# A change to a kernel

A Trainium2 kernel in raw Bass. Each change is traced through the code before it is run; then its result is given, and at the end why.

## The inputs

The reference program's inputs, by name, type and shape:

~~~text
x: float32 [12500, 64]
src: int32 [212500]
dst: int32 [212500]
edge_attr_16: float32 [212500, 16]
L0_gnn_enc_W: float32 [64, 64]
L0_gnn_enc_b: float32 [64]
L0_gnn_msg_W1: float32 [3, 144, 64]
L0_gnn_msg_b1: float32 [3, 64]
L0_gnn_msg_W2: float32 [3, 64, 64]
L0_gnn_msg_b2: float32 [3, 64]
L0_gnn_gru_Wih: float32 [3, 64, 192]
L0_gnn_gru_Whh: float32 [3, 64, 192]
L0_gnn_gru_bih: float32 [3, 192]
L0_gnn_gru_bhh: float32 [3, 192]
L0_gnn_ro_W1: float32 [64, 64]
L0_gnn_ro_b1: float32 [64]
L0_gnn_ro_W2: float32 [64, 64]
L0_gnn_ro_b2: float32 [64]
~~~

## The kernel

This version passes the check below. Parts that the changes do not touch are left out, as marked.

~~~python
import concourse.bass as bass
from concourse import mybir
from contextlib import ExitStack
F32 = mybir.dt.float32
BF16 = mybir.dt.bfloat16
I32 = mybir.dt.int32
U32 = mybir.dt.uint32
U8 = mybir.dt.uint8
ALU = mybir.AluOpType
ACT = mybir.ActivationFunctionType
AX = mybir.AxisListType
LAYERS = 3
HID = 64
EDGE_DIM = 16
NODES = 12500
EDGES = 212500
EDGE_TILES = 8
STEP = EDGE_TILES * 128
STEPS = -(-EDGES // STEP)
WINDOW = 96
KEDGE = WINDOW + 1 + EDGE_DIM
GROUP = 4
GROUPS = STEPS // GROUP
BLOCKS = 2
RUN = EDGE_TILES // BLOCKS
PAIR = 2 * HID
HOT = WINDOW + 2
# ... lines 28 to 32 left out
LOOPS = STEPS // LOOP_STEPS
CHUNK = 468
CPART = CHUNK // 4
CHUNKS = -(-NODES // CHUNK)
LOOPED = CHUNKS - 1
HALF = LOOP_STEPS // 2
NPAD = CHUNKS * CHUNK
NWIN = NPAD + WINDOW
# ... lines 41 to 43 left out
NLAST = (CHUNKS - 1) * CHUNK + LAST_PARTS * 4
END_PARTS = 96
END = NLAST - 2 * END_PARTS
SPANS = [(c * CHUNK, CHUNK // 4, 4) for c in range(CHUNKS - 1)] + [((CHUNKS - 1) * CHUNK, (END - (CHUNKS - 1) * CHUNK) // 4, 4), (END, END_PARTS, 2)]
FAST_CHUNKS = len(SPANS)
# ... lines 49 to 51 left out
GATHER_SLOTS = LOOP_STEPS
# ... lines 53 to 58 left out
ROW_SLOTS = 7
# ... lines 60 to 63 left out
AHEAD_OF = 5
PIECE = (128 - SP_ROWS) // PIECES
SINGLE_SEMS = 4
SINGLES = GROUPS - 1
# ... lines 68 to 74 stand in the diff
GRU_OPS = 6
NORM_OPS = 9
EPS = 1e-5
def build(nc, io):
    with ExitStack() as ctx:
        def sb(name, shape, dt=F32):
            return ctx.enter_context(nc.sbuf_tensor(name, shape, dt))
        def sem(name):
            return ctx.enter_context(nc.semaphore(name))
        p_tab = [nc.dram_tensor(f"p_tab{l}", [NPAD, HID], F32).ap() for l in range(LAYERS)]
        q_tab = [nc.dram_tensor(f"q_tab{l}", [NWIN, HID], F32).ap() for l in range(LAYERS)]
# ... lines 86 to 100 left out
        enc_w1 = sb("enc_w1", [128, 2, 2 * HID])
# ... lines 102 to 104 left out
        w2t_b2 = sb("w2t_b2", [HID, LAYERS, 2 * HID + HID + 1])
        wih = sb("wih", [HID, LAYERS, 3 * HID])
        gate_w = sb("gate_w", [128, LAYERS, 4 * HID])
        sum_w = sb("sum_w", [128, LAYERS, 4 * HID])
        count_w = sb("count_w", [HID + 1, LAYERS, 3 * HID])
# ... lines 110 to 121 left out
        dst_i = sb("dst_i", [128, STEPS, EDGE_TILES], I32)
# ... lines 123 to 136 left out
        flags = sb("flags", [1, 2], I32)
# ... lines 138 to 141 left out
        sums = sb("sums", [128, NWIN + 4])
        x_halves = sums[:, 0:ENC_PAIRS * CHUNK]
        idx_all = sb("idx_all", [128, STEPS, EDGE_TILES], U32)
# ... lines 145 to 151 stand in the diff
        pick = [sb(f"pick{s}", [128, STEP]) for s in range(2)]
        hot_rows = [pick[s][:, 0:GROUP * 128] for s in range(2)]
        windows_sb = sb("windows_sb", [128, GROUP, BLOCKS * PAIR])
        spare = [pick[s][:, GROUP * 128:STEP] for s in range(2)]
        windows_of = [windows_sb[:, s, :] for s in range(GROUP)] + [
            spare[s // 2][:, s % 2 * BLOCKS * PAIR:(s % 2 + 1) * BLOCKS * PAIR] for s in range(GROUP)]
        hot_t_all = windows_sb[:].rearrange("p s f -> p (s f)").bitcast(BF16)
        hot_t = [hot_t_all[:, s * EDGE_TILES * WINDOW:(s + 1) * EDGE_TILES * WINDOW].rearrange("p (g n) -> p g n", n=WINDOW) for s in range(2)]
        source = sb("source", [128, LAYERS, 2, HID])
        zr = sb("zr", [128, CHUNK])
# ... lines 162 to 164 left out
        raw_nodes = zr[0:GROUPS, 0:128].bitcast(I32)
        offsets = p_src[ROW_SLOTS].rearrange("p t f -> p (t f)")[0:GROUPS, 0:128].bitcast(I32)
        first_i = both[0:STEPS // 2, 0:2 * BLOCKS * 128].bitcast(I32)
# ... lines 168 to 171 left out
        folds = sb("folds", [128, BLOCKS, PAIR])
        counts_all = sb("counts", [128, 2 * CHUNK], BF16)
        counts = [counts_all[:, s * GROUP * BLOCKS * 34:(s + 1) * GROUP * BLOCKS * 34].rearrange("p (b c) -> p b c", c=34) for s in range(2)]
        chunk = counts_all[:].bitcast(F32)[:, 0:CHUNK]
        chunk_sum = sb("chunk_sum", [128, CHUNK])
        n_hi = sb("n_hi", [128, CHUNK])
        zdiff = sb("zdiff", [128, CHUNK])
        h_next = sb("h_next", [128, CHUNK])
        spots = zdiff[0:STEPS // 2, 0:2 * STEPS].rearrange("p (k s) -> p k s", k=2)
# ... lines 181 to 188 stand in the diff
        yc = sb("yc", [CPART, 4, HID])
        ysq = sb("ysq", [CPART, 4, HID])
        ysum = sb("ysum", [CPART, 4])
        ymean = sb("ymean", [CPART, 4])
        vsum = sb("vsum", [CPART, 4])
        veps = sb("veps", [CPART, 4])
        sd = sb("sd", [CPART, 4])
        rstd = sb("rstd", [CPART, 4])
        y_out = sb("y_out", [CPART, 4, HID])
        bank = [ctx.enter_context(nc.psum_tensor(f"bank{i}", [128, 512], F32)) for i in range(5)]
        iota_ps = bank[0][:, 0:WINDOW]
        sum_ps = bank[1]
        zr_ps, n_ps, pq_ps = bank[2], bank[3], bank[4]
        work_ps = ctx.enter_context(nc.psum_tensor("work_ps", [128, 3 * EDGE_TILES * HID], F32))
# ... lines 203 to 214 left out
        dst_in = sem("dst_in")
        steps_in = sem("steps_in")
        weights_in = sem("weights_in")
# ... lines 218 to 220 left out
        setup = sem("setup")
        vw_ps = sem("vw_ps")
        vw_sb = sem("vw_sb")
# ... lines 224 to 226 left out
        sums_clear = sem("sums_clear")
# ... lines 228 to 232 left out
        idx_all_in = sem("idx_all_in")
        first_in = sem("first_in")
# ... lines 235 to 255 left out
        enc_in = sem("enc_in")
        x_in = [sem(f"x_in{q}") for q in range(len(X_PIECES))]
        w1_ps = sem("w1_ps")
# ... lines 259 to 265 stand in the diff
        gathered = [sem(f"gathered{s}") for s in range(GATHER_SLOTS)]
        nodes_raw = sem("nodes_raw")
        offsets_made = sem("offsets_made")
# ... lines 269 to 307 left out
            return (k - s) * (each // slots) + each
        def cols(c):
            return bass.ds(c * CHUNK, CHUNK)
# ... lines 311 to 321 stand in the diff
        def settle(eng):
            eng.sem_inc(pace, 1)
        def load_flags(eng):
            eng.wait_ge(windows, 1)
            return (eng.value_load(flags[0:1, 0:1], min_val=1, max_val=MAX_PASSES),
                    eng.value_load(flags[0:1, 1:2], min_val=0, max_val=STEPS + MAX_PASSES))
        def run_slow(eng, l, passes, lead=None, front=None, back=None, trail=None, chunk_begin=None,
                     chunk_stage=None, end_pass=None, end_passes=None):
            k0 = 0 if l == 0 else passes * (l * STEPS)
            last = k0 + passes * STEPS - 1
# ... lines 332 to 366 left out
        def gathers_of(m):
            return LAST_TILES if m == STEPS - 1 else EDGE_TILES - has_singles(m)
        def has_singles(m):
            return m % GROUP == GROUP - 1 and m // GROUP < SINGLES
        def single_rows(eng, kind, l, m, first, n, landed):
            k = l * STEPS + m
            table = p_tab[l].bitcast(U8).rearrange("n b -> (n b)")
# ... lines 374 to 407 left out
        def span_rows(table, c):
            at, p, each = SPANS[c]
            return table[at:at + p * each].rearrange("(p j) f -> p j f", j=each)
        def nodes_of(c):
            return slice(SPANS[c][0], SPANS[c][0] + wide(c))
        def results_of(c):
            return (bank[0] if c == LOOPS else n_ps)[0:SPANS[c][1], 0:SPANS[c][2] * HID]
        def group_bases(eng, kind, g):
            return nc.values_load_multi_w_load_instructions(
                base_i[0:1, GROUP * g:GROUP * (g + 1)], engines=(kind,), min_val=0, max_val=NODES,
                skip_runtime_bounds_check_because="base_i is a destination, at most NODES")[1]
        def parts(c):
            return LAST_PARTS if isinstance(c, int) and c == CHUNKS - 1 else CPART
# ... lines 421 to 427 stand in the diff
        @block.sync
        def _(sp):
            sp.dma_start(enc_wt[HID:128], io["enc_wt"]).then_inc(enc_in, 16)
            sp.dma_start(w1_nodes[HID:128], io["w1_nodes"]).then_inc(enc_in, 16)
# ... lines 432 to 448 stand in the diff
                             first_rel.rearrange("r (s b p) -> r s b p", s=2, b=BLOCKS)[:, :, b]).then_inc(rel_stored, 16)
            sp.wait_ge(zeroed, 1)
            sp.dma_start(q_tab[0][NPAD:NWIN, :], zeros[0:WINDOW, 0:HID]).then_inc(zero_rows, 16)
            for l in range(1, LAYERS):
                sp.dma_start(q_tab[l][NLAST:NWIN, :].rearrange("(p j) f -> p j f", j=2),
                             zeros[0:(NWIN - NLAST) // 2, 0:2 * HID].rearrange("p (j f) -> p j f", j=2)).then_inc(zero_rows, 16)
            passes, slow = load_flags(sp)
            def lead(l, m, k, g, s):
                if s % HALF == 0:
# ... lines 458 to 460 left out
                    sp.dma_start(idx[h][:], io["src"][:, bass.ds(m, HALF), :]).then_inc(idx_in[h], 16)
            def front(l, m, k, g, s):
# ... lines 463 to 467 left out
                sp.dma_start(pick[s][WINDOW + 1:KEDGE, :].rearrange("f (t p) -> f t p", p=128),
                             io["edge_s"][bass.ds(m, 1)].rearrange("o (t f) p -> f (o t) p", f=EDGE_DIM)).then_inc(edge_in[s], 16)
                base = sp.value_load(base_i[0:1, bass.ds(m, 1)], min_val=0, max_val=NODES)
                sp.dma_start(source[0:WINDOW, l, s, :], q_tab[l][bass.ds(base, WINDOW), :]).then_inc(edge_in[s], 16)
# ... lines 472 to 480 left out
            def chunk_stage(l, j, c, last):
                if l == LAYERS - 1 and j == 2:
                    sp.wait_ge(norm, c * NORM_OPS + 1)
                    settle(sp)
                    sp.dma_start(x_rows[0:parts(c)], chunk_rows(io["x_pad"], c, parts(c))).then_inc(xr_in, 16)
# ... lines 486 to 502 left out
            def shift_counts(c):
                sp.wait_ge(kept, last_of(0, c) + 1)
                first = max(SPANS[c][0], 1)
# ... lines 506 to 550 left out
        def _(pool):
# ... lines 552 to 563 left out
            pool.dma_start(enc_w[HID:128, :], io["enc_W"]).then_inc(weights_in, 16)
            pool.dma_start(enc_b[HID:128, :], io["enc_b"]).then_inc(weights_in, 16)
            pool.dma_start(w2t_b2[:], io["w2t_b2"]).then_inc(weights_in, 16)
            pool.dma_start(wih[:], io["wih"]).then_inc(weights_in, 16)
            pool.dma_start(bias_zr[:], io["bih"][0:128, :]).then_inc(weights_in, 16)
            pool.dma_start(bias_hzr[:], io["bhh"][0:128, :]).then_inc(weights_in, 16)
            pool.dma_start(bias_in[:], io["bih"][128:192, :]).then_inc(weights_in, 16)
            pool.dma_start(bias_hn[HID:128, :], io["bhh"][128:192, :]).then_inc(weights_in, 16)
            pool.dma_start(ro_w1[HID:128, :], io["ro_W1"]).then_inc(weights_in, 16)
            pool.dma_start(ro_b1[:], io["ro_b1"]).then_inc(weights_in, 16)
            pool.dma_start(ro_w2b[:], io["ro_w2b"]).then_inc(weights_in, 16)
            for s in range(2):
                pool.dma_start(source[WINDOW:KEDGE, :, s, :], io["w1_edge"]).then_inc(weights_in, 16)
            pool.dma_start(w1_edges[:], io["w1_edges"]).then_inc(weights_in, 16)
            pool.wait_ge(setup, 1)
            pool.dma_start(gate_w[HID:128, :, 0:2 * HID], io["whh"][:, :, 0:2 * HID]).then_inc(weights_in, 16)
            pool.dma_start(gate_w[HID:128, :, 3 * HID:4 * HID], io["whh"][:, :, 2 * HID:3 * HID]).then_inc(weights_in, 16)
            pool.wait_ge(consts, 2)
            ones = (pick[0][WINDOW:128, :], msg[0][:], pick[1][WINDOW:128, :], msg[1][:], hid[HID:HID + 1, :])
            for n, rows in enumerate(ones):
                if n:
# ... lines 585 to 590 stand in the diff
                if s % HALF == 0:
                    pool.wait_ge(idx_in[h], arrivals(k, s, 16, LOOP_STEPS))
                pool.wait_ge(added, slot_free(k, GATHER_SLOTS))
                settle(pool)
                short = isinstance(m, int) and m == STEPS - 1
                for t in range(LAST_TILES if short else EDGE_TILES):
                    rows = LAST_ROWS if short and t == LAST_TILES - 1 else 128
                    pool.indirect_dma_start(
                        out=p_src[s][0:rows, t, :], out_offset=None, in_=p_tab[l][0:NODES, :],
                        in_offset=bass.IndirectOffsetOnAxis(ap=idx[h][0:rows, s % HALF, t:t + 1], axis=0)).then_inc(gathered[s], 16)
            def end_pass(l, w, k):
                pool.wait_ge(added, done(k))
                settle(pool)
                each = 16 * EDGE_TILES * STEPS // GATHER_SLOTS
                pool.inc_swdge_sem(gathered, [each] * (GATHER_SLOTS - 1) + [each - SHORT], mode="sub")
                pool.sem_inc(pass_read, 1)
# ... lines 607 to 614 stand in the diff
                        for t in range(gathers_of(m)):
                            rows = LAST_ROWS if m == STEPS - 1 and t == LAST_TILES - 1 else 128
                            pool.indirect_dma_start(
# ... lines 618 to 623 stand in the diff
        @block.tensor
        def _(pe):
            pe.wait_ge(enc_in, 32)
# ... lines 627 to 658 stand in the diff
            for t in range(2):
                last = nc.tensor.matmul(n_ps[0:WINDOW + 1, 0:HID], enc_b_last[HID:128, :], w1_nodes[HID:128, 0, t * HID:(t + 1) * HID],
                                        start=(t == 0), stop=(t == 1))
            last.then_inc(enc_bias_ps, 1)
            pe.wait_ge(enc_bias, 2)
            passes, slow = load_flags(pe)
            def lead(l, m, k, g, s):
# ... lines 666 to 668 left out
                for g in range(EDGE_TILES):
                    last = nc.tensor.transpose(hott_ps[0:WINDOW, g * 128:(g + 1) * 128], hot_t[s][:, g, :], ident[:])
                last.then_inc(flipped, 1)
            def front(l, m, k, g, s):
# ... lines 673 to 676 left out
                for g in range(EDGE_TILES):
                    last = nc.tensor.matmul(pre_ps[s][:, g, :], pick[s][0:KEDGE, g * 128:(g + 1) * 128],
                                            source[0:KEDGE, l, s, :], start=True, stop=True)
                last.then_inc(combined, 1)
            def back(l, m, k, g, s):
# ... lines 682 to 685 left out
                for g in range(EDGE_TILES):
                    last = nc.tensor.matmul(sum_ps[0:HID + 1, 0:WINDOW], msg[s][:, g, :], hot[s][:, g, :],
                                            start=(g == 0), stop=(g == EDGE_TILES - 1))
                last.then_inc(scattered, 1)
# ... lines 690 to 740 left out
            def spread_step(k):
# ... lines 742 to 747 left out
                for b in range(BLOCKS):
                    last = nc.tensor.matmul(fold_ps, folds[:, b, :], hot_all[n % 2][:, s * BLOCKS + b, 1:WINDOW + 1],
# ... lines 750 to 770 left out
            def fast_chunk(l, c, j):
                n, w, here, (_, p, each) = nth(l, c), wide(c), nodes_of(c), SPANS[c]
                if j == 0:
# ... lines 774 to 777 left out
                    if l == 0:
                        first, end = here.start, NLAST if c == LOOPS else here.stop
# ... lines 780 to 824 left out
            with pe.Else():
# ... lines 826 to 830 left out
                pe.wait_ge(vw_sb, LAYERS + 1)
                for l in range(LAYERS):
                    if l == LAYERS - 1:
                        pe.wait_ge(staged, CHUNKS * l + 1)
                    run_slow(pe, l, passes, lead, front, back, None, chunk_begin, chunk_stage)
        @block.scalar
        def _(act):
            act.wait_ge(w1_ps, 1)
            act.wait_ge(zeroed, 2)
            for h in range(2):
# ... lines 841 to 860 stand in the diff
            def lead(l, m, k, g, s):
                s = s % 2
                act.wait_ge(flipped, done(k))
                act.wait_ge(combined, slot_free(k))
                nc.scalar.copy(pick[s][0:WINDOW, :], hott_ps[0:WINDOW, :]).then_inc(pick_ready, 1)
# ... lines 866 to 870 left out
            def chunk_begin(l, c):
                n, w = before(l, c), 4 * parts(c)
                act.wait_ge(gru, n * GRU_OPS + 1)
                if l:
                    act.wait_ge(h_kept, CHUNKS * l + 1)
                settle(act)
                nc.scalar.copy(chunk[HID:128, 0:w], state[HID:128, bass.ds(c * CHUNK, w)]).then_inc(chunk_h_in, 1)
            def chunk_stage(l, j, c, last):
                n, w = before(l, c), 4 * parts(c)
                if j == 0:
                    act.wait_ge(summed, done(last))
                    settle(act)
                    nc.scalar.copy(chunk_sum[0:HID + 1, 0:w], sums[0:HID + 1, bass.ds(c * CHUNK, w)]).then_inc(chunk_in, 1)
                if j == 1:
                    act.wait_ge(gates_ps, n + 1)
                    nc.scalar.activation(zr[:, 0:w], zr_ps[:, 0:w], ACT.Sigmoid, bias=bias_zr[:, l:l + 1]).then_inc(zr_ready, 1)
# ... lines 887 to 889 left out
                if j == 3 and l < LAYERS - 1:
                    act.wait_ge(gru, GRU_OPS * (n + 1) + 1)
                    settle(act)
                    nc.scalar.copy(state[HID:128, bass.ds(c * CHUNK, w)], h_next[HID:128, 0:w]).then_inc(h_kept, 1)
                if j == 4 and l < LAYERS - 1:
                    act.wait_ge(projected, n + 2)
                    act.wait_ge(stored[0], stored_before(l, c))
                    nc.scalar.copy(stage[0:parts(c)].rearrange("p t j f -> p j t f"), pq_view(pq_ps, parts(c))).then_inc(staged, 1)
                    act.wait_ge(staged, n + 2)
                    act.dma_start(chunk_rows(p_tab[l + 1], c, parts(c)), stage[0:parts(c), 0]).then_inc(stored[0], 16)
                    act.dma_start(chunk_rows(q_tab[l + 1][0:NPAD, :], c, parts(c)), stage[0:parts(c), 1]).then_inc(stored[0], 16)
                if j == 4 and l == LAYERS - 1:
                    act.wait_ge(hid_ps, c + 2)
                    act.wait_ge(norm, c * NORM_OPS + 1)
                    nc.scalar.activation(hid[0:HID, 0:w], zr_ps[0:HID, 0:w], ACT.Relu, bias=ro_b1[:]).then_inc(hid_ready, 1)
# ... lines 905 to 907 left out
                if j == 7 and l == LAYERS - 1:
# ... lines 909 to 914 left out
                    else:
                        act.dma_start(chunk_rows(io["out"][0:(CHUNKS - 1) * CHUNK, :], c), y_out[:]).then_inc(out_done, 16)
            def fast_chunk(l, c, j):
                n, w, (at, p, each) = nth(l, c), wide(c), SPANS[c]
                if j == 0:
                    act.wait_ge(kept, last_of(l, c) + 1)
                    nc.scalar.copy(chunk_sum[0:HID, 0:w], sums[0:HID, at + 1:at + 1 + w])
                    nc.scalar.copy(chunk_sum[HID:128, 0:w], sums[HID:128, at:at + w]).then_inc(chunk_in, 1)
                if j == 1:
                    act.wait_ge(gates_ps, n + 1)
                    nc.scalar.activation(zr[:, 0:w], zr_ps[:, 0:w], ACT.Sigmoid, bias=bias_zr[:, l:l + 1]).then_inc(zr_ready, 1)
                if j == 2:
                    act.wait_ge(gru, GRU_OPS * n + 3)
# ... lines 928 to 934 stand in the diff
                    act.dma_start(span_rows(p_tab[l + 1], c), stage[0:p, 0, 0:each]).then_inc(stored[0], 16)
                    act.dma_start(span_rows(q_tab[l + 1], c), stage[0:p, 1, 0:each]).then_inc(stored[0], 16)
                if j == 4 and l == LAYERS - 1:
                    act.wait_ge(hid_ps, c + 1)
                    nc.scalar.activation(hid[0:HID, 0:w], zr_ps[0:HID, 0:w], ACT.Relu, bias=ro_b1[:]).then_inc(hid_ready, 1)
# ... lines 940 to 942 left out
                if j == 7 and l == LAYERS - 1:
                    act.wait_ge(norm, (c + 1) * NORM_OPS)
                    if c == FAST_CHUNKS - 1:
# ... lines 946 to 950 left out
                    else:
                        act.dma_start(span_rows(io["out"], c), y_out[0:p, 0:each]).then_inc(out_done, 16)
            def windows_ahead(l, n, g):
                bases = group_bases(act, mybir.EngineType.Activation, g)
                for j in range(GROUP):
                    here = q_tab[l][bass.ds(bases[j] + AHEAD, REACH), :]
                    pairs = bass.AP(here.tensor, here.offset, [[HID, REACH], [1, PAIR]])
                    act.dma_start(windows_of[GROUP * (n % 2) + j][REACH:ROWS, PAIR:2 * PAIR], pairs).then_inc(ahead_in[n % 2], 16)
            with act.If(slow == 0):
                act.wait_ge(enc_bias, 2)
                for l in range(LAYERS):
# ... lines 962 to 966 left out
                    for at, n in ((windows_sb[:].rearrange("p s f -> p (s f)"), 2 * GROUP), (spare[0], GROUP), (spare[1], GROUP)):
                        act.dma_start(at[ROWS:ROWS + 1, :].rearrange("o (n f) -> o n f", f=PAIR), row.to_broadcast([1, n, PAIR])).then_inc(bias_rows, 16)
# ... lines 969 to 984 left out
                act.wait_ge(out_done, 16 * (FAST_CHUNKS + 1))
            with act.Else():
# ... lines 987 to 991 left out
                act.dma_start(state[HID:128, 0:NPAD], io["x_t"]).then_inc(state_in, 16)
                act.wait_ge(vw_sb, LAYERS)
                nc.scalar.copy(sum_w[HID:HID + 1, :, 0:3 * HID], count_w[HID:HID + 1]).then_inc(vw_sb, 1)
# ... lines 995 to 997 left out
                act.wait_ge(out_done, 16 * (CHUNKS + 2))
        @block.vector
        def _(dve):
            nc.vector.memset(zeros[:], 0.0).then_inc(zeroed, 1)
            nc.vector.memset(gate_w[:], 0.0)
            nc.vector.memset(sum_w[:], 0.0).then_inc(setup, 1)
            nc.vector.memset(enc_w1[0:HID, 1, :], 0.0)
# ... lines 1005 to 1011 stand in the diff
            nc.vector.tensor_reduce(block_low[:], blocks, AX.X, ALU.min)
# ... lines 1013 to 1018 stand in the diff
            steps_on = ident[0:STEPS // 2, 0:STEPS // 2].unsqueeze(2).to_broadcast([STEPS // 2, STEPS // 2, 2])
            for k in range(2):
                last = nc.vector.tensor_tensor(spots[:, k, :].rearrange("p (i j) -> p i j", j=2), steps_on,
                                               low_high[:, k, :].unsqueeze(1).to_broadcast([STEPS // 2, STEPS // 2, 2]), ALU.mult)
            last.then_inc(reduced, 1)
            runs = dst_i[:].rearrange("p s (b g) -> p (s b) g", g=RUN)
            dve.wait_ge(dst_in, 16)
            nc.vector.tensor_tensor(masks[:, :, 1, :], runs, runs[:, :, 0:1].to_broadcast([128, STEPS * BLOCKS, RUN]),
                                    ALU.subtract).then_inc(prepared, 1)
            dve.wait_ge(first_in, 16)
            nc.vector.tensor_tensor(first_rel.rearrange("p (j e) -> p j e", j=2), first_i.rearrange("p (j e) -> p j e", j=2),
# ... lines 1030 to 1056 left out
            def link(op):
                chain[0] += 1
                op.then_inc(setup, 1)
                dve.wait_ge(setup, chain[0])
# ... lines 1061 to 1079 left out
            dve.wait_ge(weights_in, 16 * WEIGHTS)
            dve.wait_ge(enc_bias, 1)
            nc.vector.tensor_copy(enc_b_last[HID:128, WINDOW:WINDOW + 1], enc_b[HID:128, :])
            nc.vector.tensor_tensor(bias_zr[:], bias_zr[:], bias_hzr[:], ALU.add).then_inc(bias_ready, 1)
            nc.vector.tensor_scalar(masks[:, :, 0, :], masks[:, :, 1, :], -1.0, 1.0, ALU.mult, ALU.add).then_inc(prepared, 1)
# ... lines 1085 to 1098 stand in the diff
                return rel[:, bass.ds(m, 1), :].rearrange("p o g -> p (o g)").unsqueeze(2).to_broadcast([128, EDGE_TILES, WINDOW])
            node = iota_ps.unsqueeze(1).to_broadcast([128, EDGE_TILES, WINDOW])
            def lead(l, m, k, g, s):
# ... lines 1102 to 1108 left out
            def back(l, m, k, g, s):
# ... lines 1110 to 1113 left out
                landed = arrivals(g, r, 16 * EDGE_TILES, GATHER_SLOTS)
                dve.wait_ge(gathered[r], landed - SHORT * shorts if r == GATHER_SLOTS - 1 else landed)
                dve.wait_ge(combined, done(k))
                dve.wait_ge(msg_ready, slot_free(k))
                nc.vector.tensor_tensor(pre[s][:], pre_ps[s][:], p_src[r][:], ALU.add).then_inc(added, 1)
# ... lines 1119 to 1125 left out
            def end_pass(l, w, k):
# ... lines 1127 to 1129 left out
                nc.vector.tensor_scalar(start_f[:], start_f[:], float(WINDOW), None, ALU.add).then_inc(window_step, 1)
                dve.wait_ge(window_step, (passes + 1) * l + w + 1)
                nc.vector.tensor_scalar(base_i[:], start_f[:], float(NODES), None, ALU.min).then_inc(windows, 1)
# ... lines 1133 to 1146 left out
            def chunk_stage(l, j, c, last):
# ... lines 1148 to 1170 left out
                if j == 5 and l == LAYERS - 1:
# ... lines 1172 to 1174 left out
                    nc.vector.tensor_tensor(y[0:p], pq_ps[0:p, 0:4 * HID].rearrange("p (j f) -> p j f", j=4), x_rows[0:p], ALU.add).then_inc(norm, 1)
# ... lines 1176 to 1194 left out
            def make_hot(n):
                g = n % GROUPS
                first = rel_first[:, GROUP * g:GROUP * (g + 1), :].rearrange("p s b -> p (s b)").unsqueeze(2).to_broadcast([128, GROUP * BLOCKS, HOT])
                nc.vector.tensor_tensor(hot_all[n % 2][:], first, spots_ps.unsqueeze(1).to_broadcast([128, GROUP * BLOCKS, HOT]), ALU.is_equal)
# ... lines 1199 to 1202 left out
                    nc.vector.tensor_copy(counts[n % 2][:, :, 32:34], run_counts[:].rearrange("p (b j) -> p b j", j=2))
            def make_hot_t(n):
                rows = hot_rows[n % 2][0:ROWS, :]
# ... lines 1206 to 1216 stand in the diff
                    dve.wait_ge(act_singles[n % SINGLE_SEMS], 16 * (128 - SP_ROWS) * (n // SINGLE_SEMS + 1))
                dve.wait_ge(mixed, k + 1)
                nc.vector.tensor_tensor(rows, edge_ps[k % 2], rows, ALU.add).then_inc(with_edge, 1)
# ... lines 1220 to 1235 left out
            def keep(k, base):
# ... lines 1237 to 1241 left out
                nc.vector.tensor_tensor(sums[:, here], fold_ps, sums[:, here], ALU.add).then_inc(kept, 1)
            def fast_chunk(l, c, j):
# ... lines 1244 to 1250 left out
                if j == 1:
                    dve.wait_ge(chunk_in, n + 1)
                    nc.vector.memset(sums[:, at:at + (w if c < FAST_CHUNKS - 1 else w + 4)], 0.0).then_inc(gru, 1)
# ... lines 1254 to 1257 left out
                    nc.vector.tensor_tensor(npre[:, 0:w], n_ps[0:HID, 0:w], rn[:, 0:w], ALU.add).then_inc(gru, 1)
                if j == 2:
                    dve.wait_ge(n_ready, n + 1)
                    nc.vector.tensor_tensor(n_ps[0:HID, 0:w], state[HID:128, here], n_ps[HID:128, 0:w], ALU.subtract).then_inc(gru, 1)
                    dve.wait_ge(gru, g0 + 4)
                    nc.vector.tensor_tensor(zdiff[HID:128, 0:w], zr[0:HID, 0:w], n_ps[0:HID, 0:w], ALU.mult).then_inc(gru, 1)
                    dve.wait_ge(gru, g0 + 5)
                    nc.vector.tensor_tensor(state[HID:128, here], n_ps[HID:128, 0:w], zdiff[HID:128, 0:w], ALU.add).then_inc(gru, 1)
# ... lines 1266 to 1283 left out
                if j == 6 and l == LAYERS - 1:
# ... lines 1285 to 1287 left out
                    dve.wait_ge(norm, n0 + 8)
                    if c:
                        dve.wait_ge(out_done, c * 16)
# ... lines 1291 to 1297 stand in the diff
                for s in range(2):
                    last = nc.vector.memset(spare[s], 0.0)
                last.then_inc(windows_clear, 1)
# ... lines 1301 to 1304 left out
                nc.vector.tensor_tensor(rel_first[:], dst_i[:].rearrange("p s (b g) -> p s b g", g=RUN)[:, :, :, 0],
# ... lines 1306 to 1311 left out
                dve.wait_ge(nodes_raw, 16)
                all_stored(dve, 0, FAST_CHUNKS)
                nc.vector.tensor_scalar(offsets, raw_nodes, float(ROW_BYTES), None, ALU.mult).then_inc(offsets_made, 1)
# ... lines 1315 to 1346 left out
def kernel(**inputs):
# ... lines 1348 to 1358 left out
    src = pad(a["src"], padded)[place]
    dst = pad(a["dst"], padded, NODES)
# ... lines 1361 to 1368 left out
    w2t_b2 = np.zeros((HID, LAYERS, 2 * HID + HID + 1), np.float32)
    for at in (0, HID):
        w2t_b2[:, :, at:at + HID] = a["msg_W2"].transpose(2, 0, 1)
    for at in (2 * HID + 32, 2 * HID + 34, 2 * HID + HID):
# ... lines 1373 to 1400 left out
    io = {}
    for name, v in arrays.items():
# ... lines 1403 to 1406 left out
        io[name] = nc.dram_tensor(f"in_{name}", v.shape, dt, kind="ExternalInput").ap()
    io["out"] = nc.dram_tensor("out", (NODES, HID), F32, kind="ExternalOutput").ap()
# ... lines 1409 to 1411 left out
~~~

## The check

Each version is built for the chip and then run in the instruction-level simulator with its race detector on. The run must end, and the outputs must be finite and agree with the reference within bounds. A version can fail by a data race, a semaphore race, a deadlock, NaN or inf, wrong values, a read of memory that it has not written, or a refusal by the build. The simulator fills memory that was never written with NaN and refuses most reads of bytes that still belong to an earlier tile.

## Change 1, to the kernel above

~~~diff
--- before.py
+++ after.py
@@ -68,7 +68,12 @@
 PAIRS = CHUNKS // 2
 X_PIECES = [(0, 1), (1, 4), (4, 9), (9, 14)]
 ENC_PAIRS = PAIRS + 1
-RANGES_AFTER = 10
+RANGES_AFTER = 20
+UNITS = 2 * ENC_PAIRS
+STAGES = 4
+ENC_STORED = 16 * UNITS // STAGES
+FUSED_AFTER = 6
+PRE = 4
 WEIGHTS = 16
 ONES = 6
 assert CHUNKS == 2 * PAIRS + 1 and LOOPED == LOOPS
@@ -145,7 +150,7 @@
         idx = [sb(f"idx{h}", [128, HALF, EDGE_TILES], U32) for h in range(2)]
         p_src_all = sb("p_src", [128, GATHER_SLOTS, EDGE_TILES, HID])
         p_src = [p_src_all[:, s] for s in range(GATHER_SLOTS)]
-        dst_steps = p_src_all[0:STEPS // 2, 0:4].rearrange("p s g f -> p (s g f)").bitcast(I32).rearrange("p (j e) -> p j e", j=2)
+        dst_steps = sums[0:STEPS // 2, ENC_PAIRS * CHUNK:ENC_PAIRS * CHUNK + 2 * STEP].bitcast(I32).rearrange("p (j e) -> p j e", j=2)
         hot_all = [sb(f"hot{s}", [128, GROUP * BLOCKS, HOT]) for s in range(2)]
         hot = [hot_all[s][:].rearrange("p b n -> p (b n)")[:, 0:EDGE_TILES * WINDOW].rearrange("p (g n) -> p g n", n=WINDOW) for s in range(2)]
         hot_ones = [hot_all[s][:].rearrange("p b n -> p (b n)").bitcast(BF16).rearrange("p (b n h) -> p b n h", n=HOT, h=2)[:, :, :, 1] for s in range(2)]
@@ -181,8 +186,7 @@
         units = h_next[:, 0:128]
         rn, npre, diff = n_hi[0:HID, :], zdiff[0:HID, :], h_next[0:HID, :]
         stage = sb("stage", [CPART, 2, 4, HID])
-        enc_stage = [p_src_all[0:CPART, 4 + 2 * s:6 + 2 * s].rearrange("p a g f -> p (a g f)").rearrange(
-            "p (h t j f) -> p h t j f", h=2, t=2, j=4) for s in range(2)]
+        enc_stage = [p_src_all[0:CPART, 4 + s].rearrange("p g f -> p (g f)").rearrange("p (h j f) -> p h j f", h=2, j=4) for s in range(STAGES)]
         hid = sb("hid", [HID + 1, CHUNK])
         x_rows = sb("x_rows", [CPART, 4, HID])
         y = sb("y", [CPART, 4, HID])
@@ -259,7 +263,9 @@
         w1_sb = sem("w1_sb")
         enc_projected = sem("enc_projected")
         enc_staged = sem("enc_staged")
-        stored = [sem(f"stored{s}") for s in range(2)]
+        stored = [sem(f"stored{s}") for s in range(STAGES)]
+        idx_first_in = sem("idx_first_in")
+        ahead = [sem(f"ahead{s}") for s in range(PRE)]
         idx_in = [sem(f"idx_in{h}") for h in range(2)]
         edge_in = [sem(f"edge_in{s}") for s in range(2)]
         pace = sem("pace")
@@ -311,11 +317,12 @@
         def before(l, c):
             return c + l * CHUNKS
         def stored_before(l, c):
-            return 32 * (c + CHUNKS * l + ENC_PAIRS // 2)
+            return 32 * (c + CHUNKS * l) + ENC_STORED
         def all_stored(eng, l, chunks=CHUNKS):
-            eng.wait_ge(stored[0], 32 * (chunks * l + ENC_PAIRS // 2))
+            eng.wait_ge(stored[0], 32 * chunks * l + ENC_STORED)
             if l == 0:
-                eng.wait_ge(stored[1], 32 * (ENC_PAIRS // 2))
+                for s in range(1, STAGES):
+                    eng.wait_ge(stored[s], ENC_STORED)
         def enc_rows(table, i):
             rows = table.rearrange("(c p j) f -> p c (j f)", p=CPART, j=4)
             return rows[:, i::ENC_PAIRS]
@@ -421,7 +428,8 @@
         def chunk_rows(table, c, n=CPART):
             rows = table.rearrange("(c p j) f -> c p j f", p=CPART, j=4)
             return rows[bass.ds(c, 1), 0:n].rearrange("o p j f -> (o p) j f")
-        enc_ps_of = [(sum_ps, zr_ps), (n_ps, pq_ps)]
+        enc_ps_of = [sum_ps, zr_ps, n_ps, pq_ps]
+        fused_ps = [work_ps[:, 512 * l:512 * (l + 1)] for l in range(LAYERS)]
         def pq_view(ps, n=CPART):
             return ps[0:n, :].rearrange("p (j t f) -> p j t f", j=4, t=2)
         block = ctx.enter_context(nc.Block())
@@ -432,17 +440,23 @@
             for q in range(len(X_PIECES)):
                 piece = slice(X_PIECES[q][0] * CHUNK, X_PIECES[q][1] * CHUNK)
                 sp.dma_start(x_halves[:, piece], io["x_halves"][:, piece]).then_inc(x_in[q], 16)
-            sp.dma_start(dst_steps, io["dst_steps"]).then_inc(steps_in, 16)
-            sp.dma_start(dst_i[:], io["dst"]).then_inc(dst_in, 16)
-            sp.dma_start(first_i, io["dst_first"]).then_inc(first_in, 16)
-            sp.dma_start(idx_all[:], io["src"]).then_inc(idx_all_in, 16)
-            sp.dma_start(raw_nodes, io["src_single"]).then_inc(nodes_raw, 16)
-            for i in range(ENC_PAIRS):
+            sp.dma_start(idx_all[:, 0:PRE, :], io["src"][:, 0:PRE, :]).then_inc(idx_first_in, 16)
+            for u in range(UNITS):
+                i, s = u % ENC_PAIRS, u % STAGES
                 halves = 2 if i + ENC_PAIRS < CHUNKS else 1
-                sp.wait_ge(enc_staged, i + 1)
+                table = p_tab[0] if u < ENC_PAIRS else q_tab[0][0:NPAD, :]
+                sp.wait_ge(enc_staged, u + 1)
                 settle(sp)
-                for t, table in enumerate((p_tab[0], q_tab[0][0:NPAD, :])):
-                    sp.dma_start(enc_rows(table, i), enc_stage[i % 2][:, 0:halves, t].rearrange("p h j f -> p h (j f)")).then_inc(stored[i % 2], 16)
+                sp.dma_start(enc_rows(table, i), enc_stage[s][:, 0:halves].rearrange("p h j f -> p h (j f)")).then_inc(stored[s], 16)
+                if u == 1:
+                    sp.dma_start(dst_steps, io["dst_steps"]).then_inc(steps_in, 16)
+                if u == 4:
+                    sp.dma_start(dst_i[:], io["dst"]).then_inc(dst_in, 16)
+                if u == 7:
+                    sp.dma_start(first_i, io["dst_first"]).then_inc(first_in, 16)
+                if u == ENC_PAIRS:
+                    sp.dma_start(idx_all[:, PRE:, :], io["src"][:, PRE:, :]).then_inc(idx_all_in, 16)
+                    sp.dma_start(raw_nodes, io["src_single"]).then_inc(nodes_raw, 16)
             sp.wait_ge(first_done, 1)
             for b in range(BLOCKS):
                 sp.dma_start(rel_tab[b].rearrange("(r s p) -> r s p", s=2, p=128),
@@ -585,6 +599,14 @@
                     pool.wait_ge(cleared, n)
                 nc.gpsimd.memset(rows, 1.0).then_inc(cleared, 1)
             nc.gpsimd.memset(state[0:HID, :], 0.0).then_inc(cleared, 1)
+            pool.wait_ge(idx_first_in, 16)
+            for s in range(STAGES):
+                pool.wait_ge(stored[s], 16 * len(range(s, ENC_PAIRS, STAGES)))
+            for m in range(PRE):
+                for t in range(gathers_of(m)):
+                    pool.indirect_dma_start(
+                        out=p_src[m][:, t, :], out_offset=None, in_=p_tab[0][0:NODES, :],
+                        in_offset=bass.IndirectOffsetOnAxis(ap=idx_all[:, m, t:t + 1], axis=0)).then_inc(ahead[m], 16)
             passes, slow = load_flags(pool)
             def lead(l, m, k, g, s):
                 h = s // HALF
@@ -607,8 +629,9 @@
             with pool.If(slow == 0):
                 pool.wait_ge(idx_all_in, 16)
                 for l in range(LAYERS):
-                    all_stored(pool, l, FAST_CHUNKS)
-                    for m in range(STEPS):
+                    if l:
+                        all_stored(pool, l, FAST_CHUNKS)
+                    for m in range(0 if l else PRE, STEPS):
                         k, r = l * STEPS + m, (l * STEPS + m) % ROW_SLOTS
                         if k >= ROW_SLOTS:
                             pool.wait_ge(joined, k - ROW_SLOTS + 1)
@@ -618,6 +641,9 @@
                                 out=p_src[r][0:rows, t, :], out_offset=None, in_=p_tab[l][0:NODES, :],
                                 in_offset=bass.IndirectOffsetOnAxis(ap=idx_all[0:rows, m, t:t + 1], axis=0)).then_inc(gathered[r], 16)
             with pool.Else():
+                for m in range(PRE):
+                    pool.wait_ge(ahead[m], 16 * gathers_of(m))
+                pool.wait_ge(idx_first_in, 16)
                 for l in range(LAYERS):
                     all_stored(pool, l)
                     run_slow(pool, l, passes, lead, end_pass=end_pass)
@@ -627,32 +653,31 @@
             nc.tensor.matmul(pq_ps[:, 0:2 * HID], enc_wt[HID:128].rearrange("d h k -> d (h k)"), w1_nodes[HID:128, 0, :],
                              start=True, stop=True).then_inc(w1_ps, 1)
             pe.wait_ge(w1_sb, 1)
-            for i in range(ENC_PAIRS):
+            for u in range(UNITS):
+                i, t = u % ENC_PAIRS, u // ENC_PAIRS
                 for q, (first, end) in enumerate(X_PIECES):
-                    if i == first:
+                    if u == first:
                         pe.wait_ge(x_in[q], 16)
-                if i == RANGES_AFTER:
+                if u == FUSED_AFTER:
+                    pe.wait_ge(weights_in, 16 * WEIGHTS)
+                    for l in range(LAYERS):
+                        nc.tensor.matmul(fused_ps[l][:, 0:3 * HID], w2t_b2[:, l, 0:2 * HID], wih[:, l, :], start=True, stop=True)
+                        nc.tensor.matmul(fused_ps[l][0:HID + 1, 4 * HID:7 * HID], w2t_b2[:, l, 2 * HID:], wih[:, l, :], start=True, stop=True).then_inc(vw_ps, 1)
+                if u == RANGES_AFTER:
+                    pe.wait_ge(vw_sb, LAYERS)
                     pe.wait_ge(reduced, 1)
                     for k, ps in enumerate((low_ps, high_ps)):
                         nc.tensor.matmul(ps, units[0:STEPS // 2, :], spots[:, k, :], start=True, stop=True)
                     pe.wait_ge(apart_done, 1)
                     nc.tensor.matmul(apart_ps, units, apart[:], start=True, stop=True).then_inc(ranges_ps, 1)
-                if i >= 2:
-                    pe.wait_ge(enc_staged, i - 1)
+                if u >= STAGES:
+                    pe.wait_ge(enc_staged, u - STAGES + 1)
                 xv = x_halves[:, cols(i)].rearrange("q (p j) -> q j p", j=4)
                 for j in range(4):
-                    at = j % 2 * 4 * HID
-                    last = nc.tensor.matmul(enc_ps_of[i % 2][j // 2][0:CPART, at:at + 4 * HID], xv[:, j, :],
-                                            enc_w1[:].rearrange("q h n -> q (h n)"), start=True, stop=True)
+                    last = nc.tensor.matmul(enc_ps_of[u % STAGES][0:CPART, j * PAIR:(j + 1) * PAIR], xv[:, j, :],
+                                            enc_w1[:, :, t * HID:(t + 1) * HID], start=True, stop=True)
                 last.then_inc(enc_projected, 1)
-            pe.wait_ge(enc_staged, ENC_PAIRS)
-            pe.wait_ge(weights_in, 16 * WEIGHTS)
-            for l in range(LAYERS):
-                if l:
-                    pe.wait_ge(vw_sb, l)
-                nc.tensor.matmul(zr_ps[:, 0:3 * HID], w2t_b2[:, l, 0:2 * HID], wih[:, l, :], start=True, stop=True)
-                nc.tensor.matmul(n_ps[0:HID + 1, 0:3 * HID], w2t_b2[:, l, 2 * HID:], wih[:, l, :], start=True, stop=True).then_inc(vw_ps, 1)
-            pe.wait_ge(vw_sb, LAYERS)
+            pe.wait_ge(enc_staged, UNITS)
             pe.wait_ge(cleared, ONES)
             pe.wait_ge(consts, 2)
             pe.wait_ge(bias_ready, 1)
@@ -841,20 +866,19 @@
                 half = slice(h * HID, (h + 1) * HID)
                 last = nc.scalar.copy(enc_w1[half, h, :], pq_ps[half, 0:2 * HID])
             last.then_inc(w1_sb, 1)
-            for i in range(ENC_PAIRS):
-                act.wait_ge(enc_projected, i + 1)
-                if i >= 2:
-                    act.wait_ge(stored[i % 2], 32 * (i // 2))
-                for b, ps in enumerate(enc_ps_of[i % 2]):
-                    last = nc.scalar.copy(enc_stage[i % 2][:, :, :, 2 * b:2 * b + 2, :].rearrange("p h t j f -> p j h t f"),
-                                          ps[0:CPART, :].rearrange("p (j h t f) -> p j h t f", j=2, h=2, t=2))
-                last.then_inc(enc_staged, 1)
-            act.wait_ge(setup, 1)
-            for l in range(LAYERS):
-                act.wait_ge(vw_ps, l + 1)
-                nc.scalar.copy(sum_w[:, l, 0:3 * HID], zr_ps[:, 0:3 * HID])
-                nc.scalar.copy(gate_w[WINDOW - HID:HID, l, 0:3 * HID], n_ps[WINDOW - HID:HID, 0:3 * HID])
-                nc.scalar.copy(count_w[HID:HID + 1, l, :], n_ps[HID:HID + 1, 0:3 * HID]).then_inc(vw_sb, 1)
+            for u in range(UNITS):
+                act.wait_ge(enc_projected, u + 1)
+                if u >= STAGES:
+                    act.wait_ge(stored[u % STAGES], 16 * (u // STAGES))
+                nc.scalar.copy(enc_stage[u % STAGES].rearrange("p h j f -> p j h f"),
+                               enc_ps_of[u % STAGES][0:CPART, :].rearrange("p (j h f) -> p j h f", j=4, h=2)).then_inc(enc_staged, 1)
+                if u == FUSED_AFTER:
+                    act.wait_ge(setup, 1)
+                    for l in range(LAYERS):
+                        act.wait_ge(vw_ps, l + 1)
+                        nc.scalar.copy(sum_w[:, l, 0:3 * HID], fused_ps[l][:, 0:3 * HID])
+                        nc.scalar.copy(gate_w[WINDOW - HID:HID, l, 0:3 * HID], fused_ps[l][WINDOW - HID:HID, 4 * HID:7 * HID])
+                        nc.scalar.copy(count_w[HID:HID + 1, l, :], fused_ps[l][HID:HID + 1, 4 * HID:7 * HID]).then_inc(vw_sb, 1)
             passes, slow = load_flags(act)
             act.wait_ge(cleared, ONES)
             act.wait_ge(bias_ready, 1)
@@ -928,7 +952,7 @@
                     nc.scalar.activation(n_ps[HID:128, 0:w], npre[:, 0:w], ACT.Tanh, bias=bias_in[:, l:l + 1]).then_inc(n_ready, 1)
                 if j == 4 and l < LAYERS - 1:
                     act.wait_ge(projected, n + 1)
-                    act.wait_ge(stored[0], 32 * (n + ENC_PAIRS // 2))
+                    act.wait_ge(stored[0], 32 * n + ENC_STORED)
                     nc.scalar.copy(stage[0:p, :, 0:each].rearrange("p t j f -> p j t f"),
                                    zr_ps[0:p, 0:each * PAIR].rearrange("p (j t f) -> p j t f", j=each, t=2)).then_inc(staged, 1)
                     act.wait_ge(staged, n + 1)
@@ -1005,7 +1029,7 @@
             nc.vector.memset(enc_w1[HID:128, 0, :], 0.0).then_inc(zeroed, 1)
             nc.vector.memset(enc_b_last[HID:128, :], 0.0).then_inc(enc_bias, 1)
             nc.vector.memset(units, 1.0)
-            nc.vector.memset(sums[:, ENC_PAIRS * CHUNK:], 0.0).then_inc(sums_clear, 1)
+            nc.vector.memset(sums[:, ENC_PAIRS * CHUNK + 2 * STEP:], 0.0).then_inc(sums_clear, 1)
             dve.wait_ge(consts, 2)
             dve.wait_ge(steps_in, 16)
             blocks = dst_steps.rearrange("p j (b e) -> p j b e", b=BLOCKS)
@@ -1013,6 +1037,7 @@
             nc.vector.tensor_reduce(block_high[:], blocks, AX.X, ALU.max).then_inc(ranged, 1)
             nc.vector.memset(outside_n[:], 0.0)
             dve.wait_ge(ranged, 1)
+            nc.vector.memset(sums[:, ENC_PAIRS * CHUNK:ENC_PAIRS * CHUNK + 2 * STEP], 0.0).then_inc(sums_clear, 1)
             nc.vector.tensor_reduce(low_high[:, 0, :], block_low[:], AX.X, ALU.min)
             nc.vector.tensor_reduce(low_high[:, 1, :], block_high[:], AX.X, ALU.max).then_inc(extremes, 1)
             dve.wait_ge(extremes, 1)
@@ -1085,14 +1110,14 @@
             nc.vector.tensor_scalar(row_step[:], row_f[:], float(REACH), float(REACH - AHEAD), ALU.is_ge, ALU.mult).then_inc(prepared, 1)
             dve.wait_ge(prepared, 6)
             nc.vector.tensor_tensor(row_f[:], row_f[:], row_step[:], ALU.subtract).then_inc(prepared, 1)
-            dve.wait_ge(enc_projected, ENC_PAIRS)
+            dve.wait_ge(enc_projected, UNITS)
             for i in range(2):
                 nc.vector.memset(sums[:, ENC_PAIRS // 2 * CHUNK * i:ENC_PAIRS // 2 * CHUNK * (i + 1)], 0.0).then_inc(sums_clear, 1)
             dve.wait_ge(enc_bias_ps, 1)
             for s in range(2):
                 last = nc.vector.tensor_tensor(source[WINDOW:WINDOW + 1, 0, s, :], source[WINDOW:WINDOW + 1, 0, s, :], n_ps[WINDOW:WINDOW + 1, 0:HID], ALU.add)
             last.then_inc(enc_bias, 1)
-            dve.wait_ge(sums_clear, 3)
+            dve.wait_ge(sums_clear, 4)
             dve.wait_ge(bias_ready, 1)
             passes, slow = load_flags(dve)
             def rel_of(m):
@@ -1206,11 +1231,14 @@
                 dve.wait_ge(rows_in[n % 2], 32 * (n // 2 + 1))
                 nc.vector.tensor_tensor(rows, rows, row_ps[0:ROWS, :].to_broadcast([ROWS, GROUP * 128]), ALU.is_equal).then_inc(hot_t_made, 1)
             def landed(k):
-                return 16 * sum(gathers_of(j % STEPS) for j in range(k % ROW_SLOTS, k + 1, ROW_SLOTS))
+                return 16 * sum(gathers_of(j % STEPS) for j in range(k % ROW_SLOTS, k + 1, ROW_SLOTS) if j >= PRE)
             def edge_sums(k):
                 r = k % ROW_SLOTS
                 rows = p_src[r].rearrange("p t f -> p (t f)")
-                dve.wait_ge(gathered[r], landed(k))
+                if k < PRE:
+                    dve.wait_ge(ahead[k], 16 * gathers_of(k))
+                else:
+                    dve.wait_ge(gathered[r], landed(k))
                 if has_singles(k % STEPS):
                     n = nth_single(k // STEPS, k % STEPS)
                     dve.wait_ge(sp_singles[n % SINGLE_SEMS], 16 * SP_ROWS * (n // SINGLE_SEMS + 1))
@@ -1291,7 +1319,7 @@
                     nc.vector.tensor_tensor(y_out[0:p, 0:each], yc[0:p, 0:each], rstd[0:p, 0:each].unsqueeze(2).to_broadcast([p, each, HID]), ALU.mult).then_inc(norm, 1)
             with dve.If(slow == 0):
                 last_masks = masks[:, STEPS * BLOCKS - 1]
-                dve.wait_ge(enc_staged, ENC_PAIRS)
+                dve.wait_ge(enc_staged, UNITS)
                 nc.vector.tensor_copy(spots_ps, iota_i[:]).then_inc(in_psum, 1)
                 dve.wait_ge(cleared, ONES)
                 nc.vector.memset(windows_sb[:], 0.0)
~~~

### Trace

1. Hunks in order.
- Constants: RANGES_AFTER 20, UNITS, STAGES 4, ENC_STORED, FUSED_AFTER 6, PRE 4.
- `dst_steps` moves from `p_src_all` slots 0-3 to the `sums` columns after `x_halves`.
- `enc_stage` becomes four views, slots 4-7 of `p_src_all`.
- `stored` has four semaphores; `idx_first_in` and `ahead[0..3]` are new.
- `stored_before` and `all_stored` are recounted.
- `enc_ps_of` is four single banks; `fused_ps` lies in `work_ps`.
- SP: 28 stores, with input loads interleaved.
- Pool: 4 early gather steps into slots 0-3. The fast path drops `all_stored` at l=0 and starts at m=4. The slow path waits for `ahead`.
- PE and ACT: 28 units, with the weight products at u=6.
- DVE: the clear of `sums` is split, `sums_clear` goes to 4, and `landed` and `edge_sums` are recounted.

2. Constants. STEPS=208, CHUNKS=27 and ENC_PAIRS=14, so UNITS=28. `LOOPED == LOOPS` gives LOOPS=26 and LOOP_STEPS=8, hence 8 slots. Each `stored[s]` gets 28/4=7 stores of 16, which is 112 = ENC_STORED. Later stores on `stored[0]` add 32 per chunk, as `32 * n + ENC_STORED` expects.

3. `dst_steps`: columns 6552 to 8600 of a `sums` of 12636+96+4=12736 columns. The first memset now starts at 8600 and the x pieces end at 6552. The middle strip is cleared after `dve.wait_ge(ranged, 1)`, which follows the last reduction reading it. `sums_clear` counts 1+1+2=4, matching the new wait. These bytes stay apart.

4. Encoder PSUM reuse. Unit 4 reuses `sum_ps`; PE waits `enc_staged >= 1`, which is unit 0's copy. Unit 27 waits for 24, which is unit 23 on the same bank. Four matmuls of 128 columns fill 512 fp32, one bank. The moving operand `enc_w1[:, :, t*HID:...]` is [128,2,64], and the copy reads `(j h f)` in that order. Shapes agree.

5. `enc_stage` reuse by ACT. Unit 4 waits `stored[0] >= 16`, and unit 24 waits `stored[0] >= 96`, the six earlier stores of that stage. Each wait needs every increment issued so far on that semaphore, so no partial DMA count can pass for another.

6. Could the products at u=6 lock up? PE waits for `weights_in`, whose pool DMAs need from another engine only `setup`, incremented early by DVE. PE issues the products before unit 6. ACT copies unit 6 and then the products, while PE runs on through unit 9 and waits for `enc_staged` 7, which is unit 6. ACT reaches that without PE's unit 10. Each `fused_ps[l]` has its own 2 KiB bank: columns 0-191 and 256-447, each a single `start=True` matmul, so nothing accumulates across the cleared bits. PE waits `vw_sb >= LAYERS` before the ranges at u=20. No cycle appears.

7. SP loads. `steps_in` goes out at u=1, `dst_in` at 4, `first_in` at 7, all before PE's u=20 wait for `reduced` and `apart_done`. The lines producing `apart_done` are left out. On the printed lines the order is feasible.

8. Early gathers. Pool waits `stored[s] >= 16 * len(range(s, 14, 4))`: 64, 64, 48, 48. These are exactly units 0-13, all the `p_tab[0]` stores, so the table is written. Destinations are slots 0-3, no longer `dst_steps`, while the encoder stages use 4-7. `idx_first_in` covers `idx_all[:, 0:4]`, and the later load writes `PRE:`. Steps 0-2 gather 8 tiles and step 3 gathers 7, and DVE waits for `16 * gathers_of(k)`. `landed` leaves out j below 4. Counts match.

9. Question: what protects slots 4-6 from the first fast-path gathers? At l=0, m=4 gives k=4 and r=4. `if k >= ROW_SLOTS` is false until k=7, so there is no `joined` wait. `if l:` skips `all_stored`. The target `p_src[4]` is the same memory as `enc_stage[0]`; slots 5 and 6 are `enc_stage[1]` and `[2]`. Units 14-27, the `q_tab` half, still pass through these stages: unit 24 uses stage 0, 25 stage 1, 26 stage 2.

10. Earlier pool waits that might cover this:
- The `stored` waits of step 8 stop at unit 13.
- `idx_all_in >= 16` comes from a DMA issued after SP has merely issued store 14; it says nothing about later stores. Per the Trainium skill's page on DMA, even two DMAs through the same engine are not ordered, and only the completion semaphore is an ordering.
- `load_flags(pool)` waits `windows >= 1`. The producing DVE lines are left out. The known dependence is on PE's range product, issued before unit 20's matmuls. The printed DVE wait for `enc_projected` UNITS stands later, just before DVE loads the flags itself. Even that would show neither ACT's copy nor SP's store completion for units 24 to 26.

11. By hand: PE issues the ranges and DVE makes the flags. Pool has issued its 31 early gathers, having no wait on `ahead` in the fast branch, and now issues m=4. ACT may still copy unit 24 into `enc_stage[0]`, or SP's store may still read it. No semaphore joins that store to the gather. The removed `all_stored(pool, 0, FAST_CHUNKS)` was the wait requiring 112 on all four. The early gathers take much queue time, so overlap may be rare in practice, but duration is no ordering.

12. Could values also suffer? If a gather lands first, its rows would go to `q_tab[0]`, or ACT would overwrite the gathered rows. That is a consequence of the same race.

13. Slot 7 and the slow path. DVE writes `offsets` in slot 7 after `all_stored(dve, 0, FAST_CHUNKS)`, which waits 112 on each. The slow path keeps `all_stored(pool, l)` and waits for `ahead`. Both close.

14. Weighing. Bank reuse, counts, the `dst_steps` move and the early gathers are all closed by named waits. One access stays unordered: gathers m=4, 5 and 6 of layer 0 against the copies and stores of the late `q_tab` units in the same bytes. Only an unseen wait behind `windows` could cover it. The forecast is a reported data race.

Verdict before the run: it fails with a data race (chance of passing: 20 in 100).

### Result

The version failed with a data race.

~~~text
RaceCondition: Single-core race (core 0)
WRITE(p_src) without proper synchronization with prior op READ(p_src) that updates stored0 to 112, but this WRITE only waited on stored0 >= 64. Both are SDMA packets (numbered per (queue, engine) ring, over the whole run, in the order their producers registered them): prior is packets on HWDGE queue of SP (qSPDynamicHW) engines 0,1,2,3,4,5,6,7,8,9,10,11,12 (#36 on engine 0); current is packets on SWDGE queue 0 (qPoolDynamic) engines 0,1,2,3,4,5,6,7,8,9,10,11,12,13,14,15 (#47 on engine 0): different DMA queues, and nothing but a waited semaphore orders packets across queues. Remedy: wait the ea [cut]
Prior Instruction I-138 :  SP DMACopy out=[dt.float32@q_tab0_set+299520:[[256, 117], [419328, 2], [1, 256]]] in=[dt.float32@p_src_set+2048:[[4096, 117], [256, 2], [1, 256]]] queue=qSPDynamicHW mode=Copy oob_is_err=True cce_op=AluOpType.bypass single_packet=False ant_dge_precooked=True  update:S[stored0]+=16
Current Instruction I-37694 :  PL DMACopy out=[dt.float32@p_src_set+2048:[[4096, 128], [1, 64]]] in=[dt.float32@p_tab0_set:[[64, 12500], [1, 64]], dt.uint32@idx_all_set+32:[[1664, 128], [1, 1]], R[Pool_last_index_37692]] queue=qPoolDynamic mode=Copy oob_is_err=True cce_op=AluOpType.bypass single_packet=False ant_dge_precooked=False  update:S[gathered4]+=16
~~~

## Trying a fix

Steps 9 to 11 found this fault. `p_src_set+2048` is slot 4; `q_tab0_set+299520` is pair 10, hence unit 24, whose store raises `stored0` to 112. The gather's `idx_all_set+32` is m=4, and its queue waited only for 64. The added `if l:` removed the needed wait.

~~~diff
--- before.py
+++ after.py
@@ -630,6 +630,5 @@
                 pool.wait_ge(idx_all_in, 16)
                 for l in range(LAYERS):
-                    if l:
-                        all_stored(pool, l, FAST_CHUNKS)
+                    all_stored(pool, l, FAST_CHUNKS)
                     for m in range(0 if l else PRE, STEPS):
                         k, r = l * STEPS + m, (l * STEPS + m) % ROW_SLOTS
~~~

At layer 0 Pool now waits for 112 on all four `stored` semaphores before step 4, so units 24 to 26 have left slots 4 to 6. The 31 early gathers still run ahead. The printed encoder lines wait for no later gather, so no cycle appears, and chunk stores on `stored[0]` come after ACT has itself waited for 112. The remaining risk is a second race hidden behind this one, likely in left-out lines about the moved buffers. Chance of passing: 82 in 100.

The patched version passed the check.

The run confirms that the reported race is gone and that no second failure lay behind it in the simulator; the patched version was not run on a chip. The patch cures the fault. It keeps the four early gather steps and gives up the overlap of step 4 onward with the late stores. It also waits for `stored[3]`, whose slot 7 takes no fast gather. Waiting for `stored[m - PRE]` before m=4, 5 and 6 would be narrower.

## Why change 1 failed

A buffer that a DMA reads may be written again only by something ordered after that read. For a DMA on another queue, that order must come from a waited semaphore, such as the reader's completion semaphore at its full count, waited for by the writer or by something that the writer follows. Before the change, the unconditional `all_stored(pool, l, FAST_CHUNKS)` stood before every fast gather of layer 0, and each encoder store follows ACT's copy through `enc_staged`.

A chip can be harmed: the store runs on SP's queue and the gather on Pool's, and nothing but a waited semaphore orders packets across queues, so gathered rows could enter `q_tab[0]`. How often is not run.

The trace in hindsight. The forecast was right. Steps 9 and 10 decided it.

One false count is in step 11: the removed wait is called "the wait requiring 112 on all four". Before the change it required 32 * (14 // 2) = 224 on each of two semaphores; 112 on four is what the new helper gives. Step 10 is too strict where it calls the completion semaphore the only ordering: within one ring a later packet's write does come after an earlier packet's read. That order is missing here because the store and the gather are on different queues.

Step 10 left `windows` open because its producing lines are left out. The message settles that no wait behind it covers the store. Step 7 rested on the unprinted `apart_done` lines. The patched version's pass bears out, in the simulator, step 6's finding of no deadlock and the order of step 7.

To carry over. When a kernel starts gathers early behind a narrower wait and drops the full one, check each later destination slot for a second use, here as a store's staging buffer, and require the last store's completion count before a DMA on another queue overwrites it.
